# A change to a kernel

A Trainium2 kernel in raw Bass. Each change is traced through the code before it is run; then its result is given, and at the end why.

## The inputs

From the reference program:

~~~python
kernel_name = 'mk_prb_d2_jaxref_r4_43e25d'
~~~

The reference program's inputs, by name, type and shape:

~~~text
L0_attn_x: float32 [2, 2048, 256]
L0_attn_norm1_w: float32 [256]
L0_attn_W_in: float32 [256, 1064]
L0_attn_conv_w: float32 [544, 3]
L0_attn_conv_b: float32 [544]
L0_attn_dt_bias: float32 [8]
L0_attn_A_log: float32 [8]
L0_attn_D: float32 [8]
L0_attn_norm_gate_w: float32 [512]
L0_attn_W_out: float32 [512, 256]
L0_attn_norm2_w: float32 [256]
L0_attn_mlp_w1: float32 [256, 1024]
L0_attn_mlp_b1: float32 [1024]
L0_attn_mlp_w2: float32 [1024, 256]
L0_attn_mlp_b2: float32 [256]
L0_ffn_Wq: float32 [256, 256]
L0_ffn_routers: float32 [255, 256]
L0_ffn_leaf_keys: float32 [256, 256]
L0_ffn_leaf_values: float32 [256, 256]
L0_ffn_Wout_w: float32 [256, 256]
L0_ffn_Wout_b: float32 [256]
L1_attn_in_proj_w: float32 [1156, 256]
L1_attn_conv_w: float32 [640, 1, 4]
L1_attn_conv_b: float32 [640]
L1_attn_dt_bias: float32 [4]
L1_attn_A_log: float32 [4]
L1_attn_D_param: float32 [4]
L1_attn_norm_w: float32 [512]
L1_attn_out_proj_w: float32 [256, 512]
L1_ffn_Wr: float32 [256, 8]
L1_ffn_W1: float32 [8, 256, 1024]
L1_ffn_b1: float32 [8, 1024]
L1_ffn_W2: float32 [8, 1024, 256]
L1_ffn_b2: float32 [8, 256]
~~~

## The kernel

This version passes the check below. Parts that the changes do not touch are left out, as marked.

~~~python
import concourse.bass as bass
from concourse import mybir
from contextlib import ExitStack
P = 128
D = 256
KD = D // P
DI = 512
T = 512
CH = 4
NB, SEQ = 2, 2048
NT = NB * SEQ
STEPS = NT // T
TILES = NT // P
NE = 8
HID = 1024
HB = HID // P
CAP = NT * 2 // NE
LEAVES = 256
# ... lines 19 to 29 left out
ACT = mybir.ActivationFunctionType
# ... lines 31 to 39 stand in the diff
    def wait_ge(self, eng, step, n):
        value = step * self.per + n
        if isinstance(value, int) and value <= 0:
            return
        eng.wait_ge(self.sem, value + self.base if self.base else value)
def counted(signal, per):
    return Signal(signal.sem, per, signal.base + STEPS * signal.per)
class Chain:
    def __init__(self, sem, per, base=0):
        self.links, self.step, self.n = Signal(sem, per, base), None, 0
    def after(self, per):
        then = counted(self.links, per)
        return Chain(then.sem, per, then.base)
    def begin(self, step):
        self.step, self.n = step, 0
    def resume(self, step):
        self.step = step
    def put(self, ins):
        self.n += 1
        ins.then_inc(self.links.sem, 1)
    def see(self, eng, back=0):
        self.links.wait_ge(eng, self.step, self.n - back)
    def end(self):
        assert self.n == self.links.per, (self.n, self.links.per)
class Layer:
    def __init__(self, name, taps, state, heads, cpart, tree):
# ... lines 66 to 71 left out
        head = ["dt"] + self.blocks
        if tree:
            head = ["hT0", "hT1"] + head + ["gate0", "gate1"]
# ... lines 75 to 80 left out
        self.head = [] if tree else head
# ... lines 82 to 85 left out
LAYERS = [Layer("m0", 3, 16, 8, 32, True), Layer("m1", 4, 64, 4, 64, False)]
def program(nc, d, out):
    ctx = ExitStack()
    with ctx:
        def sb(name, shape, dt=fp32):
            return ctx.enter_context(nc.sbuf_tensor(name, shape, dt))
# ... lines 92 to 96 left out
        def sem(name):
            return ctx.enter_context(nc.semaphore(name))
        def sig(name, per=1):
            return Signal(sem(name), per)
# ... lines 101 to 106 left out
        nhalf = sb("nhalf", [P, 8])
        W = []
        for L in LAYERS:
# ... lines 110 to 113 left out
            w["conv"] = sb(n + "conv", [P, 5, L.taps + 1])
            w["dtb"] = sb(n + "dtb", [P, L.heads])
            w["A"] = sb(n + "A", [P, L.heads])
            w["D"] = sb(n + "D", [P, L.heads])
# ... lines 118 to 142 left out
        x2 = sb("x2", [P, CH, D])
        mamba_room = ExitStack()
        outer, ctx = ctx, mamba_room
        tg = sb("tg", [P, CH, LEAVES])
        w1h0 = sb("w1h0", [P, HID], fp32r)
        xb = sb("xb", [P, CH, D])
        xo = sb("xo", [P, CH, D])
        nT = sb("nT", [P, KD, T])
        xp = sb("xp", [P, CH, D])
        h = sb("h", [P, CH, D])
# ... lines 153 to 159 stand in the diff
        mv = sb("mv", [P, CH, 2])
        st6 = sb("st6", [P, CH, 6])
        ve = sb("ve", [P, 2 * CH])
        rs = sb("rs", [P, 2 * CH])
        gs = sb("gs", [P, 2, CH])
        xin = sb("xin", [P, CH, D])
        xn = sb("xn", [P, CH, D])
# ... lines 167 to 172 left out
        S = sb("S", [64, DI])
        zs = sb("zs", [P, 2, DI])
# ... lines 175 to 182 left out
        yb = sb("yb", [P, 2, DI])
        junk = sb("junk", [P, DI], bf16)
        ssq = sb("ssq", [P, 2 * CH])
        ry = sb("ry", [P, 2 * CH])
        yT = sb("yT", [P, CH, P])
        lp = sb("lp", [P, 2, CH, LEAVES // 2])
        leaf = sb("leaf", [P, CH, LEAVES])
        h2Th = under("h2Th", [P, KD, T], fp32r)
        h2T = sb("h2T", [P, KD, T])
# ... lines 192 to 196 left out
        EX = lp1[:, 0:384].rearrange("p (j n) -> p j n", j=3)
        DT, WEND, ADT, DA = (lp1[:, 384 + P * k:384 + P * (k + 1)] for k in range(4))
# ... lines 199 to 271 left out
        x_loaded = sig("x_loaded", 16)
# ... lines 273 to 289 left out
        sets = []
        for L in LAYERS[0:1]:
# ... lines 292 to 332 left out
        s1.x_loaded = [sig(n + f"x_loaded{q}", 8) for q in range(2)]
# ... lines 334 to 343 left out
        (s1.zs, s1.xsb, s1.xdt, s1.xs, s1.g_full, s1.bs, s1.t1, s1.intra_full, s1.y0, s1.yg, s1.ssq, s1.ry,
         s1.yT, s1.x2, s1.S) = (counted(x, CH) for x in (
            s0.zs, s0.xsb, s0.xdt, s0.xs, s0.g_full, s0.bs, s0.t1, s0.intra_full, s0.y0, s0.yg, s0.ssq, s0.ry,
            s0.yT, s0.x2, s0.S))
        s1.E, s1.M, s1.rv = (sig(n + name, CH) for name in ("decays", "mask_ready", "y_var"))
        mv_sig = sig("var_ready")
# ... lines 350 to 363 stand in the diff
        xb_sig = sig("residual_ready", CH)
        am_sig = sig("up_silu", HB)
# ... lines 366 to 403 left out
        def apart(eng):
            eng.sem_inc(places, 1)
# ... lines 406 to 414 left out
        def front_wait(eng, L, s, i, name):
            k, m = front_use(L, name)
            s.f_full[k].wait_ge(eng, i, m + 1)
            return bank[k]
# ... lines 419 to 423 left out
        def front1(eng, kind, n):
            first = 1 if n == 0 else 2 * n
# ... lines 426 to 469 left out
        def _(sp):
            def load(dst, src, s, n=16):
                sp.dma_start(dst, src).then_inc(s, 16)
            def rows(name, n):
                return d[name].partition_broadcast(P)
            def load_x(i):
                h_sig.wait_ge(sp, i, 0)
                sp.dma_start(xin[:, :, :], x_rows[bass.ds(T * i, T), :].rearrange("(c p) d -> p c d", p=P)
                             ).then_inc(x_loaded.sem, 16)
            def load_residual(i):
                xb_sig.wait_ge(sp, i, 0)
# ... lines 481 to 510 left out
            def store_back(b):
                xo_sig.wait_ge(sp, b, CH)
                sp.dma_start(rows_d[bass.ts(b, T), 0:D].rearrange("(c p) d -> p c d", p=P),
                             xo[:, :, :]).then_inc(rows_stored.sem, 16)
# ... lines 515 to 567 left out
            def load_hT(i):
                front1(sp, "z", CH * (i - 1) - 1)
                sp.dma_start((hT, h2T)[i % 2][:, :, :], xnT_d[i]).then_inc(s1.hT_loaded[i % 2].sem, 16)
            def store_out(b, c):
                s1.x2.wait_ge(sp, b, c + 1)
                sp.dma_start(out_rows[b * T + c * P:b * T + (c + 1) * P, :], x2[:, c, :]
                             ).then_inc(out_stored[c].sem, 16)
            def load_x1(i):
                s1.x2.wait_ge(sp, i - 1, 0)
# ... lines 577 to 617 left out
            for e in range(1, NE):
                w1_low.wait_ge(sp, e - 1, PAIRS)
                load_w1(e)
                w2_low.wait_ge(sp, e - 1, PAIRS)
# ... lines 622 to 629 stand in the diff
            g.memset(ident[:, :], 0.0).then_inc(consts, 1)
# ... lines 631 to 634 left out
            g.memset(nhalf[:, :], -0.5).then_inc(consts, 1)
# ... lines 636 to 642 left out
            for q in range(0, STEPS + 1, STEPS // NB):
                g.memset(flags[:, q:q + 1], 0.0).then_inc(consts, 1)
            def rstd(i):
                mv_sig.wait_ge(pool, i, 1)
                h_sig.wait_ge(pool, i, 0)
                g.tensor_tensor(rs[:, :], ve[:, :], nhalf[:, 0:8], ALU.pow).then_inc(rs_sig.sem, 1)
            def xrows(L, s, i, c):
                nh, hp, q = L.heads, L.hp, c % 2
                s.xsb.wait_ge(pool, i, c + 1)
                s.w_end.wait_ge(pool, i, 1)
                if c >= 2:
                    front_wait(pool, L, s, i, f"state{c-2}")
                else:
                    front_wait(pool, L, s, i - 1, f"state{c+2}")
# ... lines 657 to 660 left out
                s.y0.wait_ge(pool, i, c - 1)
# ... lines 662 to 672 stand in the diff
                apart(pool)
                ch.put(g.tensor_scalar(ry[:, c:c + 1], ssq[:, c:c + 1], 1.0 / DI, 1e-5, ALU.mult, ALU.add))
                ch.see(pool)
                g.tensor_tensor(ry[:, c:c + 1], ry[:, c:c + 1], nhalf[:, 0:1], ALU.pow).then_inc(s.ry.sem, 1)
            def back_sum(b):
                sets[0].x2.wait_ge(pool, b, CH)
                x1_stored.wait_ge(pool, b, 0)
                xo_sig.wait_ge(pool, b, 0)
# ... lines 681 to 694 stand in the diff
                ch.put(g.tensor_scalar(tg[:, :, :], tg[:, :, :], 0.5, 0.5, ALU.mult, ALU.add))
                ch.see(pool)
                n = 1
                src = None
                while n < LEAVES:
# ... lines 700 to 709 left out
                    else:
# ... lines 711 to 713 left out
                        if last:
                            left.then_inc(leaf_sig.sem, 1)
# ... lines 716 to 721 left out
            def next_rstd(b, c):
                nve_sig.wait_ge(pool, b, c + 1)
                xo_sig.wait_ge(pool, b, c - 3)
                g.tensor_tensor(nrs[:, c:c + 1], nve[:, c:c + 1], nhalf[:, 0:1], ALU.pow).then_inc(nrs_sig.sem, 1)
# ... lines 726 to 762 stand in the diff
            step0(0, None, 1)
# ... lines 764 to 779 left out
            def gated1(i, c):
                q = c % 2
                s1.y0.wait_ge(pool, i, c + 1)
                s1.zs.wait_ge(pool, i, c + 1)
                g.tensor_tensor(yb[:, q, :], yb[:, q, :], zs[:, q, :], ALU.mult).then_inc(s1.yg.sem, 1)
            def y_rms1(i, c):
                s1.ssq.wait_ge(pool, i, c + 1)
                s1.x2.wait_ge(pool, i, c - 3)
# ... lines 788 to 790 left out
                g.tensor_tensor(ry[:, c:c + 1], ry[:, c:c + 1], nhalf[:, 0:1], ALU.pow).then_inc(s1.ry.sem, 1)
# ... lines 792 to 846 left out
        def _(act):
# ... lines 848 to 850 left out
            def dt_exp(L, s, i):
                s.e_in.wait_ge(act, i, 1)
                n = CH * L.heads
                a.activation(dts[:, 1, 0:n], dts[:, 1, 0:n], ACT.Exp).then_inc(s.e_out.sem, 1)
            def raw(L, s, i, j):
                blk = (j - 1) % 5
                p = front_wait(act, L, s, i, L.blocks[j])
                if j == 0:
                    front_wait(act, L, s, i - L.lag, "xt3")
                    s.g_full.wait_ge(act, i - L.lag, CH)
                w = W[LAYERS.index(L)]["conv"]
                a.activation(s.u_buf[:, blk, :], p[:, :], ACT.Identity, bias=w[:, blk, L.taps:L.taps + 1],
                             scale=w[:, blk, L.taps - 1:L.taps]).then_inc(s.xb.sem, 1)
                s.halo.wait_ge(act, i - 1, j + 1)
                a.activation(xbuf[:, blk, L.halo:L.halo + T], p[:, :], ACT.Copy).then_inc(s.xb.sem, 1)
            def conv_silu(L, s, i, j):
                blk = (j - 1) % 5
                s.u.wait_ge(act, i, j + 1)
                if j == 0:
                    n, cp = L.state, L.cpart
                    a.activation(s.Ct_buf[0:n, :], s.u_buf[cp:cp + n, 4, :], ACT.Silu).then_inc(s.xc.sem, 1)
                    a.activation(s.u_buf[0:n, 4, :], s.u_buf[0:n, 4, :], ACT.Silu).then_inc(s.xc.sem, 1)
                else:
                    a.activation(s.u_buf[:, blk, :], s.u_buf[:, blk, :], ACT.Silu).then_inc(s.xc.sem, 1)
            def decay_exp(L, s, i):
                n = CH * L.heads
                s.cum_full.wait_ge(act, i, 1)
                a.activation(s.ex_buf[:, :, 0:n], CUM.rearrange("p (j n) -> p j n", j=3)[:, :, 0:n],
                             ACT.Exp).then_inc(s.ex.sem, 1)
                s.dA_stored.wait_ge(act, i, 0)
                a.activation(dAT0[:, 1:P], LOGT[:, 1:P], ACT.Exp).then_inc(s.dA.sem, 1)
            def rows_turned(L, s, i):
                for k in range(KD):
# ... lines 884 to 911 stand in the diff
                s.yg.wait_ge(act, i, c - 1)
                a.activation(zs[:, q, :], p[:, :], ACT.Silu).then_inc(s.zs.sem, 1)
                p = front_wait(act, L, s, i, f"xt{c}")
# ... lines 915 to 917 left out
            def square(L, s, i, c):
                s.yg.wait_ge(act, i, c + 1)
                s.ssq.wait_ge(act, i, c)
                if L.tree and c == 0:
                    sq2.wait_ge(act, i, 0)
                a.activation(junk[:, :], yb[:, c % 2, :], ACT.Square,
                             accum_out=ssq[:, c:c + 1]).then_inc(s.ssq.sem, 1)
            def transposed(L, s, i, c):
                s.yo_full.wait_ge(act, i, 2 * c + 1)
                a.activation(yT[:, :, :], YO[:, :].rearrange("p (k t) -> p k t", k=CH),
                             ACT.Copy).then_inc(s.yT.sem, 1)
            def square2(b, c):
                sets[0].x2.wait_ge(act, b, c + 1)
                if c == 0:
                    sets[0].ssq.wait_ge(act, b, CH)
                sq2.wait_ge(act, b, c)
                a.activation(junk[:, 0:D], x2[:, c, :], ACT.Square,
                             accum_out=ssq[:, CH + c:CH + c + 1]).then_inc(sq2.sem, 1)
            def up(b, k):
                p = back_wait(act, b, f"up{k}")
                back_wait(act, b - 1, "down3")
# ... lines 939 to 949 stand in the diff
                        back_wait(act, b - 1, "down3")
                        a.activation(lT[:, k, :], p[:, :], ACT.Copy).then_inc(lT_sig.sem, 1)
                def h2T_copies():
                    for k in range(KD):
# ... lines 954 to 969 stand in the diff
                for c in range(CH):
                    if b is not None:
                        for j in LATE_UPS[c]:
                            up(b, j)
                    if f is not None:
                        if c + 1 < CH:
                            chunk(L, s, f, c + 1)
# ... lines 977 to 984 stand in the diff
                        back_wait(act, b - 1, "rt1")
                        nT_stored.wait_ge(act, b, 0)
                        a.activation(nT[:, :, 2 * P * k:2 * P * (k + 1)],
                                     p[:, :].rearrange("p (k n) -> p k n", k=KD), ACT.Copy).then_inc(nT_sig.sem, 1)
# ... lines 989 to 994 stand in the diff
            step0(1, 0, 2)
# ... lines 996 to 1001 left out
            def raw1(i, j):
# ... lines 1003 to 1010 left out
                a.activation(ub[:, blk, :], p[:, :], ACT.Identity, bias=w[:, blk, 4:5],
                             scale=w[:, blk, 3:4]).then_inc(s1.xb.sem, 1)
# ... lines 1013 to 1023 left out
            def chunk1(i, c):
                q, n = c % 2, CH * i + c
                p = front1(act, "z", n)
                s1.yg.wait_ge(act, i, c - 1)
                a.activation(zs[:, q, :], p[:, :], ACT.Silu).then_inc(s1.zs.sem, 1)
                p = front1(act, "xt", n)
                s1.xs.wait_ge(act, i, c - 1)
                s1.y0.wait_ge(act, i, c - 1)
                a.activation(Xsb[:, q, :], p[:, :], ACT.Copy).then_inc(s1.xsb.sem, 1)
                s1.intra_full.wait_ge(act, i, c - 1)
                for k in range(NH1):
                    ins = a.activation(Xdt[:, q, P * k:P * (k + 1)], p[:, P * k:P * (k + 1)], ACT.Copy,
                                       scale=DT[:, NH1 * n + k:NH1 * n + k + 1])
                ins.then_inc(s1.xdt.sem, 1)
            def inter_read(i, c):
# ... lines 1039 to 1042 left out
                for k in range(NH1):
                    ins = a.activation(yb[:, q, P * k:P * (k + 1)], p[:, P * k:P * (k + 1)], ACT.Copy,
                                       scale=EX[:, 0, NH1 * n + k:NH1 * n + k + 1])
# ... lines 1046 to 1111 left out
            def high_tokens(u):
                up_full.wait_ge(act, u - 1, HB)
# ... lines 1114 to 1116 left out
            def hidden(u, j):
# ... lines 1118 to 1123 left out
                down_full.wait_ge(act, n // HB, n % HB)
# ... lines 1125 to 1129 left out
            for u in range(UNITS):
                e, q = divmod(u, 2)
                for j in range(HB):
# ... lines 1133 to 1140 left out
                    elif not u and j < 2:
                        high_w1(e, 2 + j)
                    elif not u and j < 5:
                        high_w2(e, j - 1)
# ... lines 1145 to 1150 stand in the diff
        @block.vector
        def _(dve):
            v = nc.vector
            count = 0
            def scale(out_, factor):
# ... lines 1156 to 1176 left out
            for k in range(KD):
                v.tensor_copy(wg[:, k, :], BACK[k][:, 0:LEAVES]).then_inc(prepped, 1)
                v.tensor_tensor(wv[:, k, :], BACK[k][:, LEAVES:2 * LEAVES], b2[:, 0, :], ALU.add).then_inc(prepped, 1)
# ... lines 1180 to 1183 left out
            def rest_of_weights():
# ... lines 1185 to 1192 left out
                for k in range(KD):
                    for a in range(2):
                        v.scalar_tensor_tensor(out=W1L[k][a], in0=w1[:, k, a * HID // 2:(a + 1) * HID // 2],
                                               scalar=n2w[:, k:k + 1], in1=W1H[k][a], op0=ALU.mult,
                                               op1=ALU.subtract).then_inc(prepped, 1)
# ... lines 1198 to 1228 left out
            def conv(L, s, i, j, ch):
# ... lines 1230 to 1242 left out
            def keep_halo(L, s, i, j):
                blk = (j - 1) % 5
                s.u.wait_ge(dve, i, j + 1)
                v.tensor_scalar(xbuf[:, blk, 0:L.halo], xbuf[:, blk, T:T + L.halo],
                                flags[:, bass.ds(i + 1, 1)], None, ALU.mult).then_inc(s.halo.sem, 1)
            def dt_ratio(L, s, i, ch):
                s.e_out.wait_ge(dve, i, 1)
                t = [dts[:, k, 0:CH * L.heads] for k in range(4)]
                ch.put(v.tensor_scalar(t[2], t[1], 2.0, None, ALU.add))
                ch.see(dve)
                ch.put(v.reciprocal(t[3], t[2]))
                ch.see(dve)
                v.tensor_tensor(t[2], t[1], t[3], ALU.mult).then_inc(s.r.sem, 1)
            def softplus(L, s, i, ch):
                n, w = CH * L.heads, W[LAYERS.index(L)]
                x, _, ratio, square, series, positive, log_decay = (dts[:, k, 0:n] for k in range(7))
# ... lines 1259 to 1277 left out
            def start(L, s, i):
# ... lines 1279 to 1282 left out
                                ALU.mult).then_inc(s.w_end.sem, 1)
# ... lines 1284 to 1290 stand in the diff
                v.reciprocal(gs[:, 0, :], rs[:, CH:]).then_inc(gs_sig.sem, 1)
# ... lines 1292 to 1320 stand in the diff
                if c >= 2:
                    front_wait(dve, L, s, i, f"state{c-2}")
                else:
                    front_wait(dve, L, s, i - 1, f"state{c+2}")
# ... lines 1325 to 1339 left out
            def sums(L, s, i, c, ch):
                q, nh, hp, n = c % 2, L.heads, L.hp, 64
                ex3 = s.ex_buf[:, :, c * nh:(c + 1) * nh]
                p = front_wait(dve, L, s, i, f"inter{c}")
# ... lines 1344 to 1358 left out
                ch.put(v.tensor_tensor(yb[:, q, :], yb[:, q, :], XD[:, q, :], ALU.add))
                ch.see(dve)
                s.intra_full.wait_ge(dve, i, c + 1)
# ... lines 1362 to 1367 stand in the diff
                if c == 0:
# ... lines 1369 to 1402 stand in the diff
                    chunk(L, s, f, 0, dve0)
                    scans(L, s, f, 1)
                for c in range(CH):
                    if f is not None:
# ... lines 1407 to 1409 left out
                        if c:
                            mixed0(s, f, c - 1)
                        if c + 2 < CH:
                            scans(L, s, f, c + 2)
                    if n is not None and c == 2:
# ... lines 1415 to 1422 stand in the diff
                        p = back_wait(dve, b, f"down{c}")
                        v.tensor_tensor(xb[:, c, :], p[:, 0:D], xb[:, c, :], ALU.add).then_inc(x1_sig.sem, 1)
                        x1_sig.wait_ge(dve, b, c + 1)
                        dveb.put(v.bn_stats(nst[:, 0:6], xb[:, c, :]))
                        dveb.see(dve)
# ... lines 1428 to 1435 left out
                    for c in range(CH):
                        nrs_sig.wait_ge(dve, b, c + 1)
# ... lines 1438 to 1443 stand in the diff
                                      p[:, 0:2 * NR].rearrange("p (c e) -> p c e", c=2)).then_inc(rt_sig.sem, 1)
                    rt_sig.wait_ge(dve, b, 2)
                    v.tensor_copy(RT[:, bass.ts(b, CH), :], rtb[:, :, NE:NR]).then_inc(dtr_sig.sem, 1)
                    dveb.put(v.tensor_reduce(sm[:, 0, :], rtb[:, :, 0:NE], AXX, ALU.max))
                    dveb.see(dve)
                    v.tensor_tensor(sx[:, 0, :, :], rtb[:, :, 0:NE],
                                    sm[:, 0, :].unsqueeze(2).to_broadcast([P, CH, NE]),
                                    ALU.subtract).then_inc(smx_sig.sem, 1)
# ... lines 1452 to 1459 left out
                    dveb.end()
            v.tensor_copy(ID0.rearrange("p (h t) -> p h t", h=4),
                          ident[:, :].unsqueeze(1).to_broadcast([P, 4, P])).then_inc(own, 1)
            v.memset(dAT0[:, 0:1], 0.0).then_inc(own, 1)
# ... lines 1464 to 1469 stand in the diff
            with dve.Fori(2, STEPS - 1) as i:
# ... lines 1471 to 1487 left out
            x, e, ratio, square, series, positive, log_decay = L1T
# ... lines 1489 to 1629 left out
                    ins = v.scalar_tensor_tensor(out=yb[:, q, sl], in0=Xsb[:, q, sl], scalar=W[1]["D"][:, k:k + 1],
                                                 in1=yb[:, q, sl], op0=ALU.mult, op1=ALU.add)
# ... lines 1632 to 1703 left out
            def gates(u):
                q = u % 2
                gathered[q].wait_ge(dve, u // 2, 64)
                v.tensor_copy(gcol[:, q, :].unsqueeze(2),
                              xg[:, q, :, D + u // 2:D + u // 2 + 1]).then_inc(gcol_sig.sem, 1)
# ... lines 1709 to 1762 left out
        def _(pe):
# ... lines 1764 to 1786 left out
            def in_proj(L, s, i, j):
                w, name = W[LAYERS.index(L)], L.blocks[j]
                p = open_front(pe, L, s, i, name)
                for k in range(KD):
                    lhsT = w["bc"][:, k, :] if j == 0 else w["x"][:, k, cols(j - 1)]
                    last = mm(p[:, :], lhsT, s.hT_buf[:, k, :], k == 0, k == 1)
                filled(last, s, L, name)
            def decay_log_sums(L, s, i):
                s.a.wait_ge(pe, i, 1)
                s.M.wait_ge(pe, i, 0)
                m = CH * L.heads
                for j, mat in enumerate((triU, strL, ones)):
                    mm(CUM[:, 32 * j:32 * j + m], mat[:, :], s.dtv_buf[:, 1, 0:m])
                last = t.transpose(LOGT, s.dtv_buf[:, 1, 0:m], ident[:, :])
                last.then_inc(s.cum_full.sem, 1)
# ... lines 1802 to 1804 left out
            def rows_turned(L, s, i):
                for k in range(KD):
                    p = open_front(pe, L, s, i, f"hT{k}")
                    for c in range(CH):
                        if k == 0:
# ... lines 1810 to 1826 stand in the diff
                        for k in range(KD):
                            last = mm(p[:, c * LEAVES:(c + 1) * LEAVES], s.hT_buf[:, k, cols(2 * g + c)],
                                      wg[:, k, :], k == 0, k == 1)
                    filled(last, s, L, f"gate{g}")
# ... lines 1831 to 1850 left out
            def recur(L, s, i, c):
# ... lines 1852 to 1859 left out
                s.y0.wait_ge(pe, i, c)
# ... lines 1861 to 1867 left out
            def y_turned(L, s, i, c):
                s.yg.wait_ge(pe, i, c + 1)
                s.x2.wait_ge(pe, i, c)
                for k in range(CH):
                    last = t.transpose(YO[:, cols(k)], yb[:, c % 2, cols(k)], ident[:, :])
                last.then_inc(s.yo_full.sem, 1)
            def project(L, s, i, c):
                w = W[LAYERS.index(L)]
                s.yT.wait_ge(pe, i, c + 1)
                for k in range(CH):
                    last = mm(YO[:, 0:D], yT[:, k, :], w["out"][:, k, :], k == 0, k == CH - 1)
                last.then_inc(s.yo_full.sem, 1)
            def up(b, j):
                h2Tl_sig.wait_ge(pe, b, 2)
                p = open_back(pe, b, f"up{j}")
                a, n = divmod(j, 4)
                for k in range(KD):
                    high, low = W1H[k][a][:, cols(n)], W1L[k][a][:, cols(n)]
                    mm(p[:, :], high, h2Th[:, k, :], k == 0, False)
                    mm(p[:, :], high, h2Tl[:, k, :], False, False)
                    last = mm(p[:, :], low, h2Th[:, k, :], False, k == KD - 1)
                back_filled(last, f"up{j}")
            def turned(b, name, src, ready, rows):
                ready.wait_ge(pe, b, rows)
                for k in range(KD):
                    p = open_back(pe, b, f"{name}{k}")
                    for c in range(CH):
                        last = t.transpose(p[:, cols(c)], src[:, c, cols(k)], ident[:, :])
                    back_filled(last, f"{name}{k}")
            def down(b, c, first, last):
                p = open_back(pe, b, f"down{c}") if first == 0 else BACK[back_use(f"down{c}")[0]]
                parts = [(lT, wv, k) for k in range(KD)] + [(am, w2, k) for k in range(HB)]
                for n in range(first, last):
                    x, w, k = parts[n]
                    ins = mm(p[:, 0:D], x[:, k, cols(c)], w[:, k, :], n == 0, n == len(parts) - 1)
                if last == len(parts):
# ... lines 1904 to 1919 stand in the diff
                    chunk(L, s, f, 0)
                for c in range(CH):
                    if b is not None:
                        for j in LATE_UPS[c]:
                            up(b, j)
# ... lines 1925 to 1927 left out
                    if f is not None:
                        if c + 1 < CH:
                            chunk(L, s, f, c + 1)
                        if c:
                            y_turned(L, s, f, c - 1)
                        recur(L, s, f, c)
                        if c:
# ... lines 1935 to 1948 stand in the diff
                        xo_sig.wait_ge(pe, b, 2 * g + 2)
# ... lines 1950 to 1954 left out
                    for g in range(2):
# ... lines 1956 to 1960 left out
                                          k == 0, k == 1)
# ... lines 1962 to 1967 stand in the diff
            with pe.Fori(2, STEPS - 1) as i:
# ... lines 1969 to 1986 left out
            def open1(kind, n):
                if kind in ("z", "xt") and n >= 2:
                    (s1.t1, s1.S)[kind == "xt"].wait_ge(pe, 0, n - 1)
                elif kind in ("z", "xt"):
                    (s1.zs, s1.xdt)[kind == "xt"].wait_ge(pe, 0, n)
                else:
                    (s1.zs, s1.xdt)[kind == "state"].wait_ge(pe, 0, min(n + 2, TILES1))
# ... lines 1994 to 2106 left out
            def up(u, j):
# ... lines 2108 to 2119 left out
            def down(u, k):
# ... lines 2121 to 2166 left out
    for L, pre in zip(LAYERS, ("L0_attn_", "L1_attn_")):
# ... lines 2168 to 2203 left out
~~~

## The check

Each version is built for the chip and then run in the instruction-level simulator with its race detector on. The run must end, and the outputs must be finite and agree with the reference within bounds. A version can fail by a data race, a semaphore race, a deadlock, NaN or inf, wrong values, a read of memory that it has not written, or a refusal by the build. The simulator fills memory that was never written with NaN and refuses most reads of bytes that still belong to an earlier tile.

## Change 1, to the kernel above

~~~diff
--- before.py
+++ after.py
@@ -31,9 +31,8 @@
 AXX = mybir.AxisListType.X
 W_FIRST, W_REST = 17, 15
 PREPPED_FIRST, PREPPED = 21, 34
-NORMED_AT = 1
 EARLY_UPS, LATE_UPS = (0, 1, 2, 3), ((4,), (5,), (6,), (7,))
-DF0, DN, DB0 = 28, 9, 11
+DF0, DT0, DN, DB0 = 13, 15, 9, 11
 class Signal:
     def __init__(self, sem, per, base=0):
         self.sem, self.per, self.base = sem, per, base
@@ -153,7 +152,7 @@
         h2Tl = sb("h2Tl", [P, KD, T], fp32r)
         w1h2 = sb("w1h2", [P, HID // 2], fp32r)
         lT = sb("lT", [P, KD, T])
-        xr3 = sb("xr3", [P, D])
+        routing_pad = sb("routing_pad", [P, D])
         dts = sb("dts", [P, 8, CH * 8])
         ex = sb("ex", [P, 3, CH * 8])
         dtv = sb("dtv", [P, 3, CH * 8])
@@ -350,14 +349,13 @@
         rs_sig = sig("rstd_ready")
         xn_sig = sig("xn_ready", CH)
         h_sig = sig("h_ready", CH)
-        kept_sig = sig("xn3_kept")
         gs_sig = sig("gate_scale_ready", 2)
         tg_sig = sig("gate_tanh", CH)
         leaf_sig = sig("leaves_ready")
         lT_sig = sig("leavesT_ready", 2)
         b_full = [sig(f"back_full{k}", len(LAYERS[0].back) // 2) for k in range(2)]
         sq2 = sig("x2_squares", CH)
-        r2_sig = sig("x2_rms", 2)
+        r2_sig = sig("x2_rms")
         h2_sig = sig("h2_ready", CH)
         h2T_sig = sig("h2T_ready", 2)
         h2Tl_sig = sig("h2T_low_ready", 2)
@@ -622,8 +620,7 @@
                 load_w2(e)
             for q in range(2):
                 scattered[q].wait_ge(sp, NE, 0)
-        pool0 = Chain(sem("pool_steps"), 19)
-        poolb = Chain(sem("pool_back0"), 3)
+        pool0 = Chain(sem("pool_steps"), 21)
         @block.gpsimd
         def _(pool):
             g = nc.gpsimd
@@ -662,11 +659,6 @@
                 g.tensor_tensor(XD[:, q, :].rearrange("p (h e) -> p h e", h=nh), x3,
                                 W[LAYERS.index(L)]["D"][:, :].unsqueeze(2).to_broadcast([P, nh, hp]),
                                 ALU.mult).then_inc(s.xd.sem, 1)
-            def gated(L, s, i, c, ch):
-                q = c % 2
-                s.y0.wait_ge(pool, i, c + 1)
-                s.zs.wait_ge(pool, i, c + 1)
-                g.tensor_tensor(yb[:, q, :], yb[:, q, :], zs[:, q, :], ALU.mult).then_inc(s.yg.sem, 1)
             def y_rms(L, s, i, c, ch):
                 s.ssq.wait_ge(pool, i, c + 1)
                 s.x2.wait_ge(pool, i, c - 3)
@@ -681,14 +673,14 @@
                 xp_sig.wait_ge(pool, b, 16)
                 for c in range(CH):
                     g.tensor_tensor(xb[:, c, :], x2[:, c, :], xp[:, c, :], ALU.add).then_inc(xb_sig.sem, 1)
-            def back_rms(b, first, last, ch):
-                sq2.wait_ge(pool, b, last)
+            def back_rms(b, ch):
+                sq2.wait_ge(pool, b, CH)
                 h2_sig.wait_ge(pool, b, 0)
-                part = slice(CH + first, CH + last)
+                part = slice(CH, 2 * CH)
                 apart(pool)
                 ch.put(g.tensor_scalar(ry[:, part], ssq[:, part], 1.0 / D, 1e-6, ALU.mult, ALU.add))
                 ch.see(pool)
-                g.tensor_tensor(ry[:, part], ry[:, part], nhalf[:, 0:last - first], ALU.pow).then_inc(r2_sig.sem, 1)
+                g.tensor_tensor(ry[:, part], ry[:, part], nhalf[:, 0:CH], ALU.pow).then_inc(r2_sig.sem, 1)
             def tree(i, ch):
                 tg_sig.wait_ge(pool, i, CH)
                 apart(pool)
@@ -726,37 +718,27 @@
             def step0(f, b, n):
                 L, s = LAYERS[0], sets[0]
                 if b is not None:
-                    poolb.begin(b)
-                    y_rms(L, s, b, 3, poolb)
-                    back_rms(b, 0, CH - 1, poolb)
-                if b is not None:
-                    back_rms(b, CH - 1, CH, poolb)
                     h2_sig.wait_ge(pool, b, CH)
                     if f is not None:
                         s.xc.wait_ge(pool, f, 6)
                     back_sum(b)
                 if f is not None:
                     pool0.begin(f)
-                    xn_sig.wait_ge(pool, f, CH)
-                    s.x2.wait_ge(pool, f, 0)
-                    apart(pool)
-                    g.tensor_copy(xr3[:, :], xn[:, CH - 1, :]).then_inc(kept_sig.sem, 1)
                     xrows(L, s, f, 0)
                     xrows(L, s, f, 1)
                     for c in range(CH):
-                        gated(L, s, f, c, pool0)
-                        if c:
-                            y_rms(L, s, f, c - 1, pool0)
+                        y_rms(L, s, f, c, pool0)
                         if c + 2 < CH:
                             xrows(L, s, f, c + 2)
-                        if n is not None and c == 2:
+                        if n is not None and c == 1:
                             rstd(n)
                     tree(f, pool0)
-                    pool0.end()
                 if b is not None:
                     for c in range(CH):
                         next_rstd(b, c)
-                    poolb.end()
+                if f is not None:
+                    back_rms(f, pool0)
+                    pool0.end()
             pool.wait_ge(w_loaded, 16 * W_FIRST)
             g.tensor_tensor(b2[:, 0, :], b2[:, 0, :], b2[:, 1, :], ALU.add).then_inc(pool_prep, 1)
             rstd(0)
@@ -884,28 +866,14 @@
                     p = front_wait(act, L, s, i, f"hT{k}")
                     front_wait(act, L, s, i - 1, "z3")
                     a.activation(s.hT_buf[:, k, :], p[:, :], ACT.Copy).then_inc(s.hT.sem, 1)
-            def head(L, s, i, between=()):
-                dt_exp(L, s, i)
-                if between:
-                    between[0]()
-                for j in range(4):
-                    raw(L, s, i, j)
-                    if between and j == 0:
-                        between[1]()
-                raw(L, s, i, 4)
-                decay_exp(L, s, i)
-                for j in range(5):
-                    conv_silu(L, s, i, j)
-                    if j == 2:
-                        leaf_sig.wait_ge(act, i, 0)
-                        gs_sig.wait_ge(act, i, 2)
-                        for k in range(2):
-                            p = front_wait(act, L, s, i, f"gate{k}")
-                            for c in range(2 * k, 2 * k + 2):
-                                a.activation(tg[:, c, :], p[:, (c % 2) * LEAVES:(c % 2 + 1) * LEAVES], ACT.Tanh,
-                                             scale=gs[:, 1, c:c + 1]).then_inc(tg_sig.sem, 1)
-                    if between:
-                        between[j + 2]()
+            def gates(L, s, i):
+                leaf_sig.wait_ge(act, i, 0)
+                gs_sig.wait_ge(act, i, 2)
+                for k in range(2):
+                    p = front_wait(act, L, s, i, f"gate{k}")
+                    for c in range(2 * k, 2 * k + 2):
+                        a.activation(tg[:, c, :], p[:, (c % 2) * LEAVES:(c % 2 + 1) * LEAVES], ACT.Tanh,
+                                     scale=gs[:, 1, c:c + 1]).then_inc(tg_sig.sem, 1)
             def chunk(L, s, i, c):
                 q = c % 2
                 p = front_wait(act, L, s, i, f"z{c}")
@@ -939,11 +907,6 @@
                 a.activation(am[:, k, :], p[:, :], ACT.Silu, bias=b1[:, k:k + 1]).then_inc(am_sig.sem, 1)
             def step0(f, b, n):
                 L, s = LAYERS[0], sets[0]
-                def last_chunk():
-                    square(L, s, b, 3)
-                    transposed(L, s, b, 3)
-                    for c in range(CH - 1):
-                        square2(b, c)
                 def lT_copies():
                     for k in range(KD):
                         p = back_wait(act, b, f"lT{k}")
@@ -954,16 +917,22 @@
                         p = back_wait(act, b, f"h2T{k}")
                         back_wait(act, b - 1, "up7")
                         a.activation(h2Th[:, k, :], p[:, :], ACT.Copy).then_inc(h2T_sig.sem, 1)
-                between = () if b is None else (
-                    last_chunk, lambda: square2(b, CH - 1), h2T_copies, lT_copies, lambda: None, lambda: None,
-                    lambda: up(b, 0))
                 if f is not None:
-                    head(L, s, f, between)
-                else:
-                    for part in between:
-                        part()
+                    decay_exp(L, s, f)
+                    for j in range(1, 5):
+                        raw(L, s, f, j)
                 if b is not None:
-                    for j in EARLY_UPS[1:]:
+                    h2T_copies()
+                if f is not None:
+                    conv_silu(L, s, f, 0)
+                    conv_silu(L, s, f, 1)
+                    gates(L, s, f)
+                if b is not None:
+                    lT_copies()
+                for j in EARLY_UPS:
+                    if f is not None and j < 3:
+                        conv_silu(L, s, f, j + 2)
+                    if b is not None:
                         up(b, j)
                 if f is not None:
                     chunk(L, s, f, 0)
@@ -977,8 +946,15 @@
                         if c:
                             square(L, s, f, c - 1)
                             transposed(L, s, f, c - 1)
+                if f is not None:
+                    square(L, s, f, CH - 1)
+                    transposed(L, s, f, CH - 1)
+                    for c in range(CH):
+                        square2(f, c)
                 if n is not None:
                     rows_turned(L, s, n)
+                    raw(L, s, n, 0)
+                    dt_exp(L, s, n)
                 if b is not None:
                     for k in range(2):
                         p = back_wait(act, b, f"nT{k}")
@@ -989,6 +965,8 @@
                     smx_sig.wait_ge(act, b, 1)
                     a.activation(sx[:, 1, :, :], sx[:, 0, :, :], ACT.Exp).then_inc(sme_sig.sem, 1)
             rows_turned(LAYERS[0], sets[0], 0)
+            raw(LAYERS[0], sets[0], 0, 0)
+            dt_exp(LAYERS[0], sets[0], 0)
             step0(0, None, 1)
             act.wait_ge(w_rest, 16 * W_REST)
             a.activation(W[1]["A"][:, :], W[1]["A"][:, :], ACT.Exp).then_inc(a_exp, 1)
@@ -1145,6 +1123,7 @@
                 if u + 1 < UNITS:
                     high_tokens(u + 1)
         dve0 = Chain(sem("dve_front0"), DF0)
+        dvedt = Chain(sem("dve_dt0"), DT0)
         dven = Chain(sem("dve_norm"), DN)
         dveb = Chain(sem("dve_back0"), DB0)
         dve1 = dve0.after(0)
@@ -1284,7 +1263,7 @@
                 s.S.wait_ge(dve, i, 0)
                 v.tensor_scalar(S[:, :], S[:, :], flags[0:64, bass.ds(i, 1)], None,
                                 ALU.mult).then_inc(s.S.sem, 1)
-            def layer_norm(L, s, i):
+            def layer_norm(L, s, i, between=None):
                 rs_sig.wait_ge(dve, i, 1)
                 tg_sig.wait_ge(dve, i, 0)
                 apart(dve)
@@ -1292,29 +1271,21 @@
                 gs_sig.wait_ge(dve, i, 1)
                 v.scalar_tensor_tensor(out=gs[:, 1, :], in0=rs[:, 0:CH], scalar=0.5, in1=gs[:, 0, :], op0=ALU.mult,
                                        op1=ALU.mult).then_inc(gs_sig.sem, 1)
-                for c in range(CH):
-                    if c == 0:
-                        kept_sig.wait_ge(dve, i, 0)
-                        s.x2.wait_ge(dve, i - 1, CH - 1)
-                    v.tensor_scalar(xn[:, c, :], xin[:, c, :], mv[:, c, 0:1], rs[:, c:c + 1],
-                                    ALU.subtract, ALU.mult).then_inc(xn_sig.sem, 1)
                 front_wait(dve, L, s, i - 1, "hT1")
                 for c in range(CH):
                     v.tensor_scalar(h[:, c, :], xin[:, c, :], mv[:, c, 0:1],
                                     rs[:, CH + c:CH + c + 1], ALU.subtract, ALU.mult).then_inc(h_sig.sem, 1)
-            def head(L, s, i, ch, between=()):
+                if between:
+                    between()
+                for c in range(CH):
+                    v.tensor_scalar(xn[:, c, :], xin[:, c, :], mv[:, c, 0:1], rs[:, c:c + 1],
+                                    ALU.subtract, ALU.mult).then_inc(xn_sig.sem, 1)
+            def dt_steps(L, s, i):
+                dvedt.begin(i)
                 dt_raw(L, s, i)
-                dt_ratio(L, s, i, ch)
-                softplus(L, s, i, ch)
-                if between:
-                    between[0]()
-                conv(L, s, i, 0, ch)
-                keep_halo(L, s, i, 0)
-                for j in range(1, 5):
-                    if between and j == NORMED_AT:
-                        between[1]()
-                    conv(L, s, i, j, ch)
-                    keep_halo(L, s, i, j)
+                dt_ratio(L, s, i, dvedt)
+                softplus(L, s, i, dvedt)
+                dvedt.end()
             def chunk(L, s, i, c, ch):
                 q, nh, hp = c % 2, L.heads, L.hp
                 s.g_full.wait_ge(dve, i, c + 1)
@@ -1362,6 +1333,9 @@
                 v.tensor_tensor(yb[:, q, :], yb[:, q, :], INTRA[:, :], ALU.add).then_inc(s.y0.sem, 1)
                 p = front_wait(dve, L, s, i, f"state{c}")
                 v.tensor_tensor(S[:, :], S[:, :], p[0:n, :], ALU.add).then_inc(s.S.sem, 1)
+                s.zs.wait_ge(dve, i, c + 1)
+                s.y0.wait_ge(dve, i, c + 1)
+                v.tensor_tensor(yb[:, q, :], yb[:, q, :], zs[:, q, :], ALU.mult).then_inc(s.yg.sem, 1)
             def mixed0(s, i, c):
                 s.yo_full.wait_ge(dve, i, 2 * c + 2)
                 s.ry.wait_ge(dve, i, c + 1)
@@ -1369,34 +1343,35 @@
                     xb_sig.wait_ge(dve, i - 1, CH)
                     h2_sig.wait_ge(dve, i - 1, CH)
                 v.scalar_tensor_tensor(out=x2[:, c, :], in0=YO[:, 0:D], scalar=ry[:, c:c + 1],
-                                       in1=xr3[:, :] if c == CH - 1 else xn[:, c, :], op0=ALU.mult,
+                                       in1=xn[:, c, :], op0=ALU.mult,
                                        op1=ALU.add).then_inc(s.x2.sem, 1)
             def step0(n, f, b):
                 L, s = LAYERS[0], sets[0]
-                def last_chunk():
-                    kept_sig.wait_ge(dve, b, 1)
-                    mixed0(s, b, CH - 1)
                 def normed():
-                    r2_sig.wait_ge(dve, b, 2)
+                    r2_sig.wait_ge(dve, b, 1)
                     back_wait(dve, b - 1, "nT1")
                     rows_stored.wait_ge(dve, b, 0)
                     for c in range(CH):
                         v.tensor_scalar(xo[:, c, :], x2[:, c, :], ry[:, CH + c:CH + c + 1], None,
                                         ALU.mult).then_inc(h2_sig.sem, 1)
-                between = () if b is None else (last_chunk, normed)
-                if b is not None:
-                    dveb.begin(b)
-                if f is not None:
-                    dve0.begin(f)
-                    head(L, s, f, dve0, between)
-                else:
-                    for part in between:
-                        part()
-                if b is not None:
+                def h2T_low():
                     for k in range(KD):
                         p = back_wait(dve, b, f"h2T{k}")
                         h2T_sig.wait_ge(dve, b, k + 1)
                         v.tensor_tensor(h2Tl[:, k, :], p[:, :], h2Th[:, k, :], ALU.subtract).then_inc(h2Tl_sig.sem, 1)
+                if b is not None:
+                    dveb.begin(b)
+                    normed()
+                if f is not None:
+                    dve0.begin(f)
+                    for j in range(4):
+                        conv(L, s, f, j, dve0)
+                        keep_halo(L, s, f, j)
+                if b is not None:
+                    h2T_low()
+                if f is not None:
+                    conv(L, s, f, 4, dve0)
+                    keep_halo(L, s, f, 4)
                 if f is not None:
                     start(L, s, f)
                     scans(L, s, f, 0)
@@ -1415,8 +1390,13 @@
                         norm(n)
                 if f is not None:
                     dve0.end()
+                def last_mixed():
+                    if f is not None:
+                        mixed0(s, f, CH - 1)
                 if n is not None:
-                    layer_norm(L, s, n)
+                    layer_norm(L, s, n, last_mixed)
+                else:
+                    last_mixed()
                 if b is not None:
                     xb_sig.wait_ge(dve, b, CH)
                     for c in range(CH):
@@ -1438,6 +1418,9 @@
                         v.tensor_scalar(xo[:, c, :], xb[:, c, :],
                                         nmv[:, c, 0:1], nrs[:, c:c + 1], ALU.subtract,
                                         ALU.mult).then_inc(xo_sig.sem, 1)
+                if n is not None:
+                    dt_steps(L, s, n)
+                if b is not None:
                     for k in range(2):
                         p = back_wait(dve, b, f"rt{k}")
                         v.tensor_copy(rtb[:, 2 * k:2 * k + 2, :],
@@ -1464,6 +1447,7 @@
             dve.wait_ge(own, 2)
             norm(0)
             layer_norm(LAYERS[0], sets[0], 0)
+            dt_steps(LAYERS[0], sets[0], 0)
             step0(1, 0, None)
             rest_of_weights()
             step0(2, 1, 0)
@@ -1810,17 +1794,7 @@
                             h_sig.wait_ge(pe, i, c + 1)
                         last = t.transpose(p[:, cols(c)], h[:, c, cols(k)], ident[:, :])
                     filled(last, s, L, f"hT{k}")
-            def head(L, s, i, between=()):
-                if between:
-                    between[0]()
-                in_proj(L, s, i, 0)
-                if between:
-                    between[1]()
-                for j in range(1, 5):
-                    in_proj(L, s, i, j)
-                decay_log_sums(L, s, i)
-                for part in between[2:]:
-                    part()
+            def gates(L, s, i):
                 for g in range(2):
                     p = open_front(pe, L, s, i, f"gate{g}")
                     for c in range(2):
@@ -1904,16 +1878,16 @@
                     back_filled(ins, f"down{c}")
             def step0(f, b, n):
                 L, s = LAYERS[0], sets[0]
-                between = () if b is None else (lambda: y_turned(L, s, b, CH - 1),
-                                                lambda: project(L, s, b, CH - 1),
-                                                lambda: turned(b, "h2T", xo, h2_sig, CH),
-                                                lambda: turned(b, "lT", leaf, leaf_sig, 1))
                 if f is not None:
-                    head(L, s, f, between)
-                else:
-                    for part in between:
-                        part()
+                    decay_log_sums(L, s, f)
+                    for j in range(1, 5):
+                        in_proj(L, s, f, j)
                 if b is not None:
+                    turned(b, "h2T", xo, h2_sig, CH)
+                if f is not None:
+                    gates(L, s, f)
+                if b is not None:
+                    turned(b, "lT", leaf, leaf_sig, 1)
                     for j in EARLY_UPS:
                         up(b, j)
                 if f is not None:
@@ -1935,14 +1909,22 @@
                             project(L, s, f, c - 1)
                 if b is not None:
                     am_sig.wait_ge(pe, b, HB)
-                    for c in range(CH):
-                        if c == CH - 1 and n is not None:
-                            rows_turned(L, s, n)
-                        down(b, c, KD if c == 0 else 0, KD + HB)
-                elif n is not None:
+                    down(b, 0, KD, KD + HB)
+                if f is not None:
+                    y_turned(L, s, f, CH - 1)
+                if b is not None:
+                    down(b, 1, 0, KD + HB)
+                if f is not None:
+                    project(L, s, f, CH - 1)
+                if b is not None:
+                    down(b, 2, 0, KD + HB)
+                if n is not None:
                     rows_turned(L, s, n)
+                if b is not None:
+                    down(b, 3, 0, KD + HB)
                 if n is not None:
                     dt_of(L, s, n)
+                    in_proj(L, s, n, 0)
                 if b is not None:
                     for g in range(2):
                         p = open_back(pe, b, f"nT{g}")
@@ -1962,6 +1944,7 @@
                         back_filled(last, f"rt{g}")
             rows_turned(LAYERS[0], sets[0], 0)
             dt_of(LAYERS[0], sets[0], 0)
+            in_proj(LAYERS[0], sets[0], 0, 0)
             step0(0, None, 1)
             pe.wait_ge(prepped, PREPPED)
             step0(1, 0, 2)
~~~

### Trace

1. Hunks in order.
 - Constants: NORMED_AT goes; DF0 28→13; DT0=15 is new.
 - `xr3` becomes `routing_pad`, same shape.
 - `kept_sig` goes; `r2_sig` per 2→1.
 - `pool0` 19→21; `poolb` goes.
 - Pool: `gated` leaves, `back_rms` covers four columns at once, and the `xr3` copy goes. `y_rms` for chunk 3 joins step f, and `rstd(n)` moves to c==1.
 - ACT: `head` is split. `raw 0` and `dt_exp` move into the previous step, as do chunk 3's square, transpose and `square2`.
 - DVE: `dvedt` chain; `layer_norm` writes `h`, then `last_mixed`, then `xn`; the yb*zs multiply moves here; `mixed0` reads `xn` for all c; `dt_steps` moves early.
 - PE: `head` is split; `in_proj 0` moves early; chunk 3's transposes and projection sit among the downs.

2. Chain counts. Old pool0: y_rms for 3 chunks is 3 of 19, leaving 16 for the tree. New: 4 + 16 + 1 (back_rms) = 21, which matches. DVE: 13 + 15 = 28, so the split is total-preserving. `dt_ratio` puts 2, leaving 13 for `softplus`, whose body is left out. `dve1 = dve0.after(0)` takes its base from the new per, 8*13. Counts close.

3. `r2_sig` per 1: one increment per `back_rms(f)`, and `normed` waits (b,1) = b+1. At b=0 the value is 1, at b=7 it is 8. Closed by `g.tensor_tensor(ry[:, part] ... nhalf[:, 0:CH], ALU.pow).then_inc(r2_sig.sem, 1)`.

4. The multiply on DVE. `s.zs.wait_ge(dve, i, c + 1)` and `s.y0.wait_ge(dve, i, c + 1)` precede it, so the in-place read of `yb` sees the finished sum. Both operands are in SBUF and fp32, which VectorE allows. ACT's wait on `yg` before rewriting `zs` still has four increments a step.

5. Could Pool hang on `rstd(n)` at c==1? It waits for `mv_sig`, set by `norm(n)` in DVE's c==2 block after `mixed0(f,1)`. That needs `ry` for chunk 1, which `y_rms(1)` has already issued, and `xrows` 2 and 3 are issued too. No cycle.

6. Could the tail hang? DVE's `last_mixed` needs project(3); PE reaches it after down 0 and down 1, whose two banks were last used by `up`. Down 2 needs DVE's read of down 0, which follows `last_mixed`, and PE issues project(3) before down 2. ACT `square2(f,3)` needs x2 chunk 3 and nothing later. `dt_exp(n)` needs `dt_raw` on DVE, behind the xo writes; these need `nrs` from Pool's `next_rstd(b)`, ahead of `back_rms(f)`. No cycle.

7. Start of a step. ACT `h2T_copies` follow raw 4; PE turns h2T after in_proj 4; DVE `h2T_low` follows conv 3, and conv 3 needs only raw 3. Pool's `s.xc.wait_ge(pool, f, 6)` needs conv_silu 4, after up 0 and up 1, which need `h2Tl`; DVE supplies that before conv 4. Front bank order stays hT, dt, blocks, gates. Closed on the printed lines.

8. Waits that went with removed blocks. Old `layer_norm` had `kept_sig.wait_ge(dve, i, 0)` and `s.x2.wait_ge(dve, i - 1, CH - 1)` before writing `xn`. Is each overwrite of `xn` still ordered after its read? `mixed0(f,c)` reads `xn[:, c, :]`. For c = 0..2, `mixed0(f,3)` waits for `yo_full` at 8, and PE's y_turned(3) waited `s.x2.wait_ge(pe, i, 3)`. Those reads are complete.

9. For c = 3, `mixed0(s, f, CH - 1)` reads `xn[:, 3, :]`. The next DVE instructions are the four `xn` writes, the fourth onto the same bytes, with no `s.x2` wait at 4 between. Does queue order close it? The Trainium skill says the DRAIN makes the next op start late, but calls it no data-visibility fence. Its measured stale cases are read-after-write; it does not say whether write-after-read is safe. This program waits for such pairs elsewhere: `h2_sig.wait_ge(dve, i-1, CH)` guards `x2` reads by DVE itself, and the deleted `s.x2` wait guarded exactly this pair's earlier form. Nothing printed replaces it; whether the detector counts this pair is not settled here.

10. Second question: who may overwrite `xin` while `xn` reads it? The SP line is `h_sig.wait_ge(sp, i, 0)` followed by the DMA into `xin`. Before, the four `xn` instructions stood ahead of the four `h` instructions on DVE, so the last `h` increment covered every read of `xin`. Now `h` comes first. For load_x(1) the wait is h_sig >= 4, met at the fourth `h` of step 0, while four `xn` reads of `xin` are still to run. For load_x(2) it is h_sig >= 8, met before `last_mixed`, which itself waits on PE, ACT and Pool; the `xn` reads come after that.

11. Does another wait on SP cover it? load_x(2) must come before `norm(2)` in step0(2,1,0), while xo_sig for b=0 comes after `layer_norm(2)`; `store_back(0)` therefore cannot stand in front of it. `load_residual(0)` waits for 0. A store of the step's decays, which depends on `dt_steps` after `xn`, could order it if it is issued first; SP's order in those lines is left out. The function's own wait no longer protects the bytes.

12. `rs`: `rstd(i)` also waits `h_sig` at 4i, but its `mv_sig` wait follows `norm(i)` on DVE, behind the `xn` reads and `dt_steps`. For `rs`, closed by `mv_sig.wait_ge(pool, i, 1)`.

13. raw(n,0) rewrites `u_buf` block 4 and waits for "xt3" and `g_full` of step f, so its PE readers are done. `softplus` overwriting `dtv` early depends on lines left out. `routing_pad` has no printed reader.

14. Weighing: counts, bank order and progress hold. Two write-after-read hazards remain: `xin`, whose DMA is released by `h_sig` before `xn` reads it, and `xn[:, 3, :]`, whose guard went. Neither is closed by a printed line, though hidden SP order may save the first and DVE order the second. The forecast is a data race, with `xin` ranked first, held with moderate confidence.

Verdict before the run: it fails with a data race (chance of passing: 37 in 100).

### Result

The version failed with a data race.

~~~text
RaceCondition: Single-core race (core 0)
WRITE(xin) without proper synchronization with prior op READ(xin) which is DVE instruction #40, but this WRITE is only synchronized with DVE instructions through #39. The current op is SDMA packets on HWDGE queue of SP (qSPDynamicHW) engines 0,1,2,3,4,5,6,7,8,9,10,11,12,13,14,15 (#34 on engine 0).
Prior Instruction I-4794 : DVE TensorScalarPtr out=[dt.float32@xn_set:[[1024, 128], [1, 256]]] in=[dt.float32@xin_set:[[1024, 128], [1, 256]], dt.float32@mv_set:[[8, 128], [1, 1]], dt.float32@rs_set:[[8, 128], [1, 1]]] op0=AluOpType.subtract reverse0=False op1=AluOpType.mult reverse1=False apply_transpose=False is_tensor_scalar_addr=False is_scalar_tensor_tensor=False is_tensor_tensor_scan=False negate_second_output=False  update:S[xn_ready]++1
Current Instruction I-87 :  SP DMACopy wait:S[h_ready]>=4 out=[dt.float32@xin_set:[[1024, 128], [256, 4], [1, 256]]] in=[dt.float32@in_L0_attn_x_set+131072:[[256, 128], [32768, 4], [1, 256]]] queue=qSPDynamicHW mode=Copy oob_is_err=True cce_op=AluOpType.bypass single_packet=False ant_dge_precooked=True  update:S[x_loaded]+=16
~~~

## Trying a fix

Step 10 found this: `h_ready` >= 4 covers DVE through #39, while #40, the first `xn` write, still reads `xin`. `load_x` must wait for `xn_sig`, whose increments now come last. Step 9's lost guard on `xn[:, 3, :]` returns as an `s.x2` wait.

~~~diff
--- before.py
+++ after.py
@@ -472,5 +472,5 @@
                 return d[name].partition_broadcast(P)
             def load_x(i):
-                h_sig.wait_ge(sp, i, 0)
+                xn_sig.wait_ge(sp, i, 0)
                 sp.dma_start(xin[:, :, :], x_rows[bass.ds(T * i, T), :].rearrange("(c p) d -> p c d", p=P)
                              ).then_inc(x_loaded.sem, 16)
@@ -1278,4 +1278,5 @@
                 if between:
                     between()
+                s.x2.wait_ge(dve, i - 1, CH)
                 for c in range(CH):
                     v.tensor_scalar(xn[:, c, :], xin[:, c, :], mv[:, c, 0:1], rs[:, c:c + 1],
~~~

Four `xn_sig` increments per step follow the four `h` increments on DVE, so the new SP wait covers both sets of reads. The `s.x2` wait asks for 4i, which `mixed0` for chunk 3 supplies just before; at i = 0 it is skipped. SP waits longer, yet `last_mixed` shows no printed need of a later SP transfer. The likely remaining risk is an early `dt_steps` or `raw` overwriting a buffer with readers in left-out lines. Passing is more likely than not. Chance of passing: 66 in 100.

The patched version passed the check.

The run confirms that `xn_sig` in `load_x` cures the reported race; the patched version was not run on a chip. The `xin` reload can no longer run beside `last_mixed` or the `xn` reads. The `s.x2` hunk was not tested alone. "Step 9's lost guard" is false: the old `CH - 1` wait reached 3 and covered chunks 0 to 2, while chunk 3 was kept in `xr3`.

## Why change 1 failed

A wait covers DVE work only up to the instruction whose increment meets it; that rule comes from the code and the message. Before the change, the order `xn` then `h` was the protection. A chip could be harmed (not run): nothing printed holds the DMA back until the `xn` reads are done. The Trainium skill, on its page "Trainium Architecture — The Big Picture", says that the engines run in parallel and are ordered only by semaphores; SP, which issues this DMA, is one of them. Later steps put `last_mixed` in between, which widens the window unless left-out SP lines close it.

The trace in hindsight. The forecast was right and by the real cause; step 10 decided it. Step 9 is false where it says that the deleted `s.x2` wait "guarded exactly this pair's earlier form": chunk 3 was read from `xr3`, whose copy was guarded by `kept_sig`. Step 11 left SP's order open; the result settles that nothing there saves `load_x(1)`. Step 13's "of step f" rests on `L.lag`, which is not printed. The pair on `xn[:, 3, :]` is ordered in the patched version by a wait that reaches 4i; whether it alone would fail was not run.

To carry over. When a change swaps the order of two groups of instructions that read one buffer, find every wait on the group that used to be last, above all the one that frees the buffer for the next DMA, and check that its semaphore still belongs to the last reader, or that another wait covers the readers that now come later, as `mv_sig` does for `rs` in step 12.
